# A change to a kernel

A Trainium2 kernel in raw Bass. Each change is traced through the code before it is run; then its result is given, and at the end why.

## The inputs

The reference program's inputs, by name, type and shape:

~~~text
x: float32 [12500, 128]
src: int32 [200000]
dst: int32 [200000]
edge_weight: float32 [200000]
L0_gnn_W: float32 [1, 128]
L1_gnn_W_n: float32 [4, 128, 64]
L1_gnn_a_src: float32 [4, 64]
L1_gnn_a_dst: float32 [4, 64]
L1_gnn_mlp_W1: float32 [256, 256]
L1_gnn_mlp_b1: float32 [256]
L1_gnn_mlp_W2: float32 [256, 128]
L1_gnn_mlp_b2: float32 [128]
L2_gnn_W: float32 [128, 128]
L2_gnn_b: float32 [128]
L3_gnn_We1: float32 [257, 128]
L3_gnn_be1: float32 [128]
L3_gnn_We2: float32 [128, 128]
L3_gnn_be2: float32 [128]
L3_gnn_Wu1: float32 [256, 128]
L3_gnn_bu1: float32 [128]
L3_gnn_Wu2: float32 [128, 128]
L3_gnn_bu2: float32 [128]
L3_gnn_gamma: float32 [128]
L3_gnn_beta: float32 [128]
~~~

## The kernel

This version passes the check below. Parts that the changes do not touch are left out, as marked.

~~~python
from contextlib import ExitStack
import concourse.bass as bass
from concourse import mybir
F32 = mybir.dt.float32
BF16 = mybir.dt.bfloat16
I32 = mybir.dt.int32
U8 = mybir.dt.uint8
ALU = mybir.AluOpType
ACT = mybir.ActivationFunctionType
AX = mybir.AxisListType
P = 128
N = 12500
F = 128
# ... lines 14 to 17 left out
NP = NT * P
# ... lines 19 to 24 left out
RANKS = N + 4 * P + 4
# ... lines 26 to 29 left out
DRANKS = NP + 2 * P
BIG = 1.0e30
SEED = 1597463007.0
RING = 8
APART = 6
FETCHED = ([NB * b + NB - 1 for b in range(3, 96, APART)], [NB * b + NB - 1 for b in range(6, 96, APART)])
DEEP = 3
# ... lines 37 to 43 left out
def prog(nc, a, out, stop=99, debug=False):
# ... lines 45 to 57 left out
    t3_d = dram("t3_d", (NP, F), F32)
    xp_d = dram("xp_d", (DRANKS, XR), F32)
    bd_d = dram("bd_d", (DRANKS, F), F32)
# ... lines 61 to 63 left out
    with ExitStack() as top:
        def sb(name, shape, dt=F32, ctx=top):
            return ctx.enter_context(nc.sbuf_tensor(name, shape, dt))
# ... lines 67 to 75 left out
        s_far = [top.enter_context(nc.semaphore(f"s_far{i}")) for i in range(DEEP)]
# ... lines 77 to 80 left out
        num = dict(grank=sb("grank", [P, NT], I32, first), gnode=sb("gnode", [P, NT], I32, first), degn=sb("degn", [P, NT], F32, first),
# ... lines 82 to 84 left out
        s_g = [top.enter_context(nc.semaphore(f"s_ring{i}")) for i in range(RING)]
        s_in = [top.enter_context(nc.semaphore(f"s_in{i}")) for i in range(3)]
        consts = dict(s_g=s_g, landed=[0] * RING, s_in=s_in, come=[0] * 3, s_far=s_far, far=[0] * DEEP, iota=iota, iotap=iotap, ident=ident, ones=ones, eps=eps,
                      idx=idx, lr=lr, regs=regs, lrf=lrf, hi=hi, lo=lo, wb=wb, num=num)
        d = dict(pen=pen_d, rowpen=rowpen_d, lrrow=lrrow_d, wcol=wcol_d, x=t0_d[:, 0:F],
                 deg=deg_d, lrn=lrn_d, far=far_d, t1=t1_d, t2=t2_d, t3=t3_d, xp=xp_d, bd=bd_d)
        with ExitStack() as ctx:
            acc = sb("acc0", [P, 1, RANKS], F32, ctx)
            with nc.psum_tensor("hist", [NT, P], F32) as hist:
                with ExitStack() as ring:
                    rows = sb("rows0", [P, 32, 4, W0], F32, ring)
                    tables = dict(wcol=wcol_d, pen=pen_d, rowpen=rowpen_d, lrrow=lrrow_d, base=base_d, rel=rel_d, qbase=qbase_d,
                                  t0=t0_d, bd=bd_d, xp=xp_d)
                    prepare(nc, sb, acc, rows, wn, vs, consts, a, tables)
                    if stop <= 0:
                        return
                    for i, n in enumerate((16, 16, 16, 16, 8)):
                        consts["landed"][i] += 16 * n
                    edge_soft(nc, sb, 1, t0_d, acc, hist, dict(consts, rows=rows), d)
                    for i, n in enumerate((32, 32, 20, 20, 19)):
                        consts["landed"][i + 3] += 16 * n
                if debug:
                    dump(nc, acc[:, :, :].rearrange("p a r -> p (a r)"), dram("acc0_d", (P, RANKS), F32))
                if stop <= 1:
                    return
                node0(nc, sb, acc, wn, vs, consts, a, d)
        first.close()
        if stop <= 2:
            return
        big = sb("big", [P, 2, RANKS])
        edge_soft(nc, sb, H, t1_d, big, None, dict(consts, dn=dn, dinv=dinv, gout=gout), d)
        if debug:
            dump(nc, big[:, :, :].rearrange("p a r -> p (a r)"), dram("acc1_d", (P, 2 * RANKS), F32))
        if stop <= 3:
            return
        node1(nc, sb, big, dn, dinv, gout, consts, a, d)
        w = {n: sb(f"w_{n}", shape, dt) for n, shape, dt in (
            ("we", [P, 2, F], F32), ("be", [P, F], F32), ("bet", [P, F], F32), ("wu", [P, 2, F], F32), ("wu2", [P, F], F32),
            ("gam", [P, F], F32), ("V", [P, F], F32), ("wg", [P, F], F32), ("bg", [P, F], F32), ("bu1", [P, 1], F32), ("v9", [9, F], BF16), ("b3", [3, 4, F], BF16),
            ("one3", [3, P], BF16))}
        consts["flist"] = sb("flist", [33, max(map(len, FETCHED)) * P], I32)
        edge_light(nc, sb, "sum", t2_d, big, dict(consts, dn=dn, w=w, a=a), d)
# ... lines 127 to 133 stand in the diff
        c[n] for n in ("ident", "iota", "iotap", "ones", "idx", "lr", "regs", "lrf", "hi", "lo", "wb"))
    full, QT = (B - 1) * EB, NB // 4
    CT, NC = 14, 7
    assert NT == CT * NC and 4 * GX + 4 * CT <= 4 * 32
    flat = rows[:, :, :, :].rearrange("p g t f -> p (g t) f")
    with ExitStack() as ctx:
        def s(name, shape, dt=F32):
            return sb(name, shape, dt, ctx)
        def sem(name):
            return ctx.enter_context(nc.semaphore(name))
        scratch = [acc[0:B, 0, k * EB:(k + 1) * EB] for k in range(6)]
        srci, srcf, dsti, dstf, wrow, hif = scratch
        hii, cum, start, rel = srci, srci, dsti, dstf
        srci, hii, dsti = srci.bitcast(I32), hii.bitcast(I32), dsti.bitcast(I32)
        xw = acc[:, 0, EB:2 * EB].rearrange("p (t f) -> p t f", f=F)
        lof = s("lof", [B, EB])
        ii, ip = s("ii", [P, P], I32), s("ip", [P, 1], I32)
        tri = s("tri", [P, P])
        prevl, nextf = s("prevl", [B, 1], I32), s("nextf", [B, 1], I32)
        pl = s("pl", [B, 2])
        pen = s("pen", [B, NB, P + 1])
        rowpen = s("rowpen", [B, 2, NB])
        bf, off = s("bf", [B, NB]), s("off", [B, 1])
# ... lines 157 to 199 left out
        def _(e):
# ... lines 201 to 203 left out
            e.dma_start(*main(dsti, a["dst"])).then_inc(s_dst, 16)
            last_rows(e, dsti, a["dst"], s_dst)
            x = a["dst"]
# ... lines 207 to 237 left out
        def _(e):
            e.wait_ge(s_src, 48)
            e.dma_start(wb[:, :], a["L0_gnn_W"][0:1, :].broadcast_to([P, F])).then_inc(s_x[0], 16)
# ... lines 241 to 247 left out
            for k in range(4 * QT):
                m, q = divmod(k, QT)
                e.wait_ge(s_tp, QT + k + 1)
                e.copy((wcol, hi, lo, lrf)[m][:, :, 4 * q:4 * q + 4], tp[k % 2][:, :, 0:B].rearrange("p t b -> p b t")).then_inc(s_ev, 1)
# ... lines 252 to 292 left out
        def _(e):
# ... lines 294 to 329 left out
            e.tensor_tensor_scan(cum, start, zp.broadcast_to([B, EB]), 0.0, ALU.add, ALU.max)
# ... lines 331 to 339 left out
            e.tensor_tensor(rel.rearrange("b (t e) -> b t e", e=P), ct, c0.unsqueeze(2).broadcast_to([B, NB, P]), ALU.subtract)
# ... lines 341 to 352 left out
            e.tensor_tensor(ri[:, :].rearrange("b (q j) -> b q j", j=4), bq,
                            bq[:, :, 0:1].broadcast_to([B, QT, 4]), ALU.subtract)
            e.drain().then_inc(s_made, 1)
            def score(x, n):
                e.tensor_tensor(xw[:, 0:n, :], x[:, :, 0:F], wbp.unsqueeze(1).broadcast_to([P, n, F]), ALU.mult)
# ... lines 358 to 379 left out
    for i, n in enumerate((3, 7, 3)):
        c["come"][i] += 16 * n
def dump(nc, src, dst):
    with nc.semaphore("s_dump" + dst.tensor.name) as s, nc.Block() as block:
        @block.sync
        def _(e):
            e.dma_start(dst, src).then_inc(s, 16)
            e.wait_ge(s, 16)
def load_values(nc, engine, ap, most):
    _, v = nc.values_load_multi_w_load_instructions(ap, engines=(engine,), min_val=0, max_val=most,
                                                    skip_runtime_bounds_check_because="no rank is above N")
    return v
def edge_light(nc, sb, mode, table, acc, c, d):
    mlp = mode == "mlp"
    NR, NS, ND, NW = RING, 4, 4, 2
    PE, DVE, SP = mybir.EngineType.PE, mybir.EngineType.DVE, mybir.EngineType.SP
    NQ = NB // 4
    with ExitStack() as ctx:
        def s(name, shape, dt=F32):
            return sb(f"{name}_{mode}", shape, dt, ctx)
        def ps(name, shape):
            return ctx.enter_context(nc.psum_tensor(f"{name}_{mode}", shape, F32))
        def sem(name):
            return ctx.enter_context(nc.semaphore(f"{name}_{mode}"))
        rows = s("rows", [P, NR, 4, F])
        idx, lr, regs = c["idx"], c["lr"], c["regs"]
        lanes = ([], FETCHED[1]) if mlp else FETCHED
# ... lines 407 to 413 stand in the diff
            w = s("w", [P, B, NB])
            crowb = s("crowb", [P, F])
            dw = s("dw", [P, ND, 4, F])
            ST = s("ST", [P, 2, 4, P])
            pre = [ps(f"pre{i}", [P, 4, P]) for i in range(2)]
            s_base = sem("s_base")
            s_edge = [sem(f"s_edge{i}") for i in range(NW)]
            s_dw = [sem(f"s_dw{i}") for i in range(ND)]
            s_st, s_ex, s_pre, s_gelu = sem("s_st"), sem("s_ex"), sem("s_pre"), sem("s_gelu")
        else:
            we2, we2T = s("we2", [P, F]), s("we2T", [P, F])
            be2, be9, betc, buc = s("be2", [P, 1]), s("be9", [P, 9]), s("betc", [P, 1]), s("buc", [P, 1])
            bu2, be3 = s("bu2", [3, F]), s("be3", [3, F])
            v9, v9r, v9p = s("v9", [9, F]), s("v9r", [9, F]), s("v9p", [9, 3, F], BF16)
            mask, degf, deg = s("mask", [9, 6]), s("degf", [NT, P]), s("deg", [NT, 3, P], BF16)
            pw = ps("pw", [P, 4, P])
            s_w, s_dd, s_p, s_pv = sem("s_w"), sem("s_dd"), sem("s_p"), sem("s_pv")
            many = [len(tiles) for tiles in lanes]
            fcol, fidx = s("fcol", [P, sum(many)]), s("fidx", [sum(many), P], I32)
            px = ps("px", [P, P])
            s_fx = sem("s_fx")
        flist = c["flist"]
        frow = [s(f"frow{q}", [P, DEEP, F]) for q in range(2)]
        s_far, before = [c["s_in"], c["s_far"]], [list(c["come"]), list(c["far"])]
# ... lines 438 to 443 left out
        def rows_of(e, engine, q, k, p, n):
            r0 = load_values(nc, engine, flist[32 * q:32 * q + 1, k * P + p:k * P + p + n], N * F * 4)
            for i in range(n):
                e.dma_start(frow[q][p + i:p + i + 1, k % DEEP, :].bitcast(U8), byte[:, bass.ds(r0[i], F * 4)]
                            ).then_inc(s_far[q][k % DEEP], 16)
        def fetch(e, engine, q):
            for k, t in enumerate(lanes[q]):
                if k >= DEEP:
                    e.wait_ge(s_mm, lanes[q][k - DEEP] // 4 + 1)
                for p in range(0, P, 16):
                    rows_of(e, engine, q, k, p, 16)
# ... lines 455 to 459 left out
        def _(e):
            if not mlp:
                a, wt = c["a"], c["w"]
                row = lambda n, k: a[n].rearrange("(o f) -> o f", o=1).broadcast_to([k, F])
# ... lines 464 to 466 left out
                e.dma_start(wt["we"][:, :, :], a["L3_gnn_We1"][0:2 * F, :].rearrange("(k p) j -> p k j", p=P)).then_inc(s_w, 16)
# ... lines 468 to 472 left out
                for t, n, k in ((wt["be"], "L3_gnn_be1", P), (wt["bet"], "L3_gnn_beta", P), (wt["gam"], "L3_gnn_gamma", P),
# ... lines 474 to 490 left out
            e.dma_start(crowb[:, :], c["crow"].broadcast_to([P, F])).then_inc(s_base, 16)
            e.dma_start(w[:, :, :].rearrange("p b t -> p (b t)"), d["wcol"]).then_inc(s_base, 16)
            for g in range(GR):
                b, q = divmod(g, NQ)
                if q == 0:
                    if b >= NW:
                        e.wait_ge(s_ex, (b - NW + 1) * NQ)
                    e.dma_start(lrb[:, b % NW, :], d["lrrow"][b:b + 1, :].broadcast_to([P, EB])).then_inc(s_edge[b % NW], 16)
# ... lines 499 to 501 left out
                for j in range(SIZE[g]):
                    e.dma_start(dw[:, g % ND, j, :], d["dst"][bass.ds(r0[4 * q + j], P), :]).then_inc(s_dw[g % ND], 16)
# ... lines 504 to 516 left out
        if not mlp and many[1]:
# ... lines 518 to 521 left out
        if mlp:
            @block.scalar
            def _(e):
                for g in range(GR):
# ... lines 526 to 529 left out
                    if 0 <= k < len(lanes[1]) and step * 6 < P:
                        rows_of(e, mybir.EngineType.Activation, 1, k, 6 * step, min(6, P - 6 * step))
        @block.tensor
        def _(e):
            e.wait_ge(s_init, 1)
            if not mlp:
# ... lines 536 to 555 left out
            def place(g, r0):
# ... lines 557 to 560 left out
                if mlp:
# ... lines 562 to 565 left out
                for j in range(SIZE[g]):
                    x = rows[:, g % NR, j, :]
                    if not mlp and 4 * g + j in lane:
                        n, k = lane[4 * g + j]
                        e.wait_ge(s_far[n][k % DEEP], before[n][k % DEEP] + 16 * P * (k // DEEP + 1))
                        x = frow[n][:, k % DEEP, :]
                    last = e.matmul(pn[g % 2][:, bass.ds(r0[j], P)], x, S[:, g % NS, j, :],
                                    start=False, stop=(j == SIZE[g] - 1))
                last.then_inc(s_mm, 1)
            lag = 1 if mlp else 0
            if mlp:
                expand(0)
            for i in range(GR + lag):
                g = i - lag
                if mlp and i + 1 < GR:
                    expand(i + 1)
                if g < 0:
                    continue
                b, q = divmod(g, NQ)
                if q == 0:
                    r0 = load_values(nc, PE, regs[REL:REL + 1, b * NB:(b + 1) * NB], 3 * P)
                place(g, r0[4 * q:4 * q + 4])
        @block.vector
        def _(e):
            e.tensor_copy(iop[:, 0, :], c["iota"][:, :])
# ... lines 591 to 596 stand in the diff
                for q in range(2 if many[1] else 1):
                    f0, f1 = q * many[0], q * many[0] + many[q]
                    b0 = lanes[q][0] // NB
                    e.tensor_scalar(fcol[:, f0:f1], idx[:, b0:b0 + APART * (many[q] - 1) + 1:APART, NB - 1].bitcast(I32), float(F * 4), None, ALU.mult)
                e.drain().then_inc(s_fx, 1)
                e.wait_ge(s_fx, 2)
                e.tensor_copy(fidx[:, :], px[0:sum(many), :])
                e.drain().then_inc(s_fx, 1)
                wt = c["w"]
                e.wait_ge(s_w, 16 * 14)
                e.tensor_copy(be9[:, :], be2[:, :].broadcast_to([P, 9]))
                e.wait_ge(s_p, 1)
                e.tensor_copy(we2T[:, :], pw[:, 0, :])
                e.tensor_copy(degf[:, :], pw[0:NT, 3, :])
                e.drain().then_inc(s_pv, 1)
                e.memset(wt["one3"][:, :], 1.0)
                p9 = c["iotap"][0:9, 0:1]
                e.tensor_scalar(mask[:, 0:1], p9, 3.0, None, ALU.is_lt)
                e.tensor_scalar(mask[:, 2:3], p9, 6.0, None, ALU.is_ge)
                for i in range(3):
                    e.tensor_scalar(mask[:, 3 + i:4 + i], p9, float(i), None, ALU.is_equal)
                e.drain()
                e.tensor_tensor(mask[:, 1:2], mask[:, 0:1], mask[:, 2:3], ALU.add)
# ... lines 620 to 661 left out
            def hot(g):
                b, q = divmod(g, NQ)
                if g >= NS:
                    e.wait_ge(s_mm, g - NS + 1)
                n = SIZE[g]
                e.tensor_tensor(S[:, g % NS, 0:n, :], iop[:, 0, :].unsqueeze(1).broadcast_to([P, n, P]),
                                lr[:, b, 4 * q:4 * q + n].unsqueeze(2).broadcast_to([P, n, P]),
                                ALU.is_equal).then_inc(s_S, 1)
            def finish(g):
                sg, ng = gathered(g)
                e.wait_ge(sg, ng)
                b, q = divmod(g, NQ)
                for j in range(SIZE[g]):
                    t = 4 * q + j
                    x = rows[:, g % NR, j, :]
                    if 4 * g + j in lane:
                        n, k = lane[4 * g + j]
                        e.wait_ge(s_far[n][k % DEEP], before[n][k % DEEP] + 16 * P * (k // DEEP + 1))
                        x = frow[n][:, k % DEEP, :]
                    e.scalar_tensor_tensor(rows[:, g % NR, j, :], iop[:, 1, :], w[:, b, t:t + 1], x, ALU.mult, ALU.add)
                e.wait_ge(s_ex, g + 1)
                e.drain()
                v = rows[:, g % NR, 0:SIZE[g], :]
                e.tensor_tensor(v, v, pre[g % 2][:, 0:SIZE[g], :], ALU.add).then_inc(s_pre, 1)
            def add(g, r0):
                e.drain()
# ... lines 688 to 693 stand in the diff
                spread(1)
            hot(0)
            for i in range(GR + lag):
                if i + 1 < GR:
                    hot(i + 1)
                if mlp and i < GR:
# ... lines 700 to 705 stand in the diff
                if g % 16 == 0:
                    most = min(16, GR - g)
                    r0 = load_values(nc, DVE, regs[QB:QB + 1, g:g + most], N)
                add(g, r0[g % 16])
            e.drain()
    for k in range(0 if mlp else len(FETCHED[0])):
        c["come"][k % DEEP] += 16 * P
    for k in range(len(FETCHED[1])):
        c["far"][k % DEEP] += 16 * P
    for g in range(GR):
        c["landed"][g % NR] += 16 * sum(4 * g + j not in FETCHED[1] + ([] if mlp else FETCHED[0]) for j in range(SIZE[g]))
CHAIN = ("score", "scoreT", "scan1", "row1", "scanI", "col1", "scan2", "row2", "scanJ", "col2", "scan3", "exp",
         "sum1", "row3", "scanT", "col3", "sum2", "row4", "scanK", "col4", "norm", "wT", "wc")
def edge_soft(nc, sb, heads, table, acc, hist, c, d):
    gat = heads > 1
    GB, last_sizes = (8, [7]) if gat else (16, [8, 8, 8, 5, 5, 5])
    TB = 4 * GB
    sizes = [GB] * ((GR - sum(last_sizes)) // GB) + last_sizes
    NBAT = len(sizes)
    first = [sum(sizes[:b]) for b in range(NBAT)]
    batch = [b for b in range(NBAT) for _ in range(sizes[b])]
    assert len(batch) == GR
# ... lines 728 to 735 left out
    PE, DVE, SP = mybir.EngineType.PE, mybir.EngineType.DVE, mybir.EngineType.SP
    ident, ones, idx, lr, regs = c["ident"], c["ones"], c["idx"], c["lr"] if heads > 1 else c["lrf"], c["regs"]
    with ExitStack() as ctx:
        def s(name, shape, dt=F32):
            return sb(f"{name}_h{heads}", shape, dt, ctx)
        def ps(name, shape):
            return ctx.enter_context(nc.psum_tensor(f"{name}_h{heads}", shape, F32))
        def sem(name):
            return ctx.enter_context(nc.semaphore(f"{name}_h{heads}"))
        rows = s("rows", [P, NR, 4, width]) if gat else c["rows"]
        early = 0 if gat else GX
        S = s("S", [P, NS, 4, P])
# ... lines 748 to 770 left out
        pn = [ps(f"pn{i}", [P, blocks, 512]) for i in range(2)]
        iop = ps("iop", [P, P + 1])
        small = ps("small", [P, 512])
        scT, rp, cp, ap = small[:, 0:P], small[0:1, P:2 * P], small[:, 2 * P:2 * P + 1], small[:, 2 * P + 8:2 * P + 8 + blocks]
        wp = ps("wp", [P, 2, TB * heads])
        if gat:
# ... lines 777 to 779 left out
            ex = ps("ex", [P, TB, 3, H])
# ... lines 781 to 784 left out
        else:
# ... lines 786 to 792 left out
            nump = ps("np", [P, 512])
# ... lines 794 to 819 left out
        def _(e):
            for b in range(NBAT):
                n, have, t0 = count[b], fetched[b], 4 * first[b]
                if gat:
                    for k in range(0, have, LB):
# ... lines 825 to 828 left out
                        e.dma_start(lrb[:, m % 2, :], d["lrrow"].rearrange("(o b) e -> o (b e)", o=1)[:, m * LB * P:(m + 1) * LB * P]
                                    .broadcast_to([P, LB * P])).then_inc(s_lrb[m % 2], 16)
# ... lines 831 to 863 left out
        def _(e):
# ... lines 865 to 877 left out
            def weights(b):
                R = count[b] * heads
                e.wait_ge(s_chain, at(b, "wT"))
                e.copy(wc[:, b % 2, 0:R], wp[:, b % 2, 0:R])
# ... lines 882 to 892 left out
            for i in range(-STEPS, GR):
# ... lines 894 to 896 left out
                for b, step in stages(i):
                    if step == 0:
                        caps(b)
                    if step == 0 and b == 0 and not gat:
                        e.wait_ge(s_init, 1)
                        for k in range(0, RANKS, 512):
                            n = min(512, RANKS - k)
                            last = e.copy(acc[:, 0, k:k + n], zb[:, 0:n])
# ... lines 905 to 912 left out
        def _(e):
# ... lines 914 to 965 left out
            def clear(g):
                if g >= 2:
                    e.wait_ge(s_add, g - 1)
                for k in range(blocks):
                    e.matmul(pn[g % 2][:, k, :], zb[:, 0:P], zb[:, :], start=True, stop=False)
                e.wait_ge(s_S, g + 1)
                e.wait_ge(s_sca, g + 1)
                if gat:
                    e.wait_ge(s_scv, g + 1)
# ... lines 975 to 986 left out
            def number():
# ... lines 988 to 994 left out
                for k, t in enumerate((cnt, pos, node)):
                    last = e.transpose(nump[:, P + 8 + k * NT:P + 8 + (k + 1) * NT], t[:, :], ident[0:NT, 0:NT])
                last.then_inc(s_off, 1)
            for i in range(-AHEAD if gat else -STEPS, GR):
# ... lines 999 to 1001 left out
                if i >= 0:
# ... lines 1003 to 1005 left out
                    clear(i)
                    for j in range(min(2, SIZE[i])):
                        place(i, j, r0[4 * (i % 4) + j])
                for k, (b, step) in enumerate(todo):
# ... lines 1010 to 1022 left out
        def _(e):
            e.tensor_copy(iop[:, 0:P], c["iota"][:, :])
            e.tensor_copy(iop[:, P:P + 1], c["iotap"][:, 0:1])
            e.memset(zb[:, :], 0.0)
            if gat:
                e.memset(acc[:, :, :], 0.0)
# ... lines 1029 to 1050 left out
            def chain_first(b, step):
# ... lines 1052 to 1054 left out
                if step == 0:
# ... lines 1056 to 1058 left out
                    if not gat and b == GX // GB and GX % GB:
# ... lines 1060 to 1062 left out
                        e.tensor_tensor(xw[:, 0:n0, :], x[:, :, 0:F], c["wb"][:, :].unsqueeze(1).broadcast_to([P, n0, F]), ALU.mult)
# ... lines 1064 to 1172 left out
            def hot(g):
# ... lines 1174 to 1177 left out
                e.tensor_tensor(S[:, g % NS, 0:n, :], iop[:, 0:P].unsqueeze(1).broadcast_to([P, n, P]),
                                lr[:, b16, t:t + n].unsqueeze(2).broadcast_to([P, n, P]),
                                ALU.is_equal).then_inc(s_S, 1)
            def halves(g):
# ... lines 1182 to 1185 left out
                e.tensor_tensor(ho[:, g % 2, 0:n, :], iop[:, 0:NT].unsqueeze(1).broadcast_to([P, n, NT]),
                                c["hi"][:, b16, t:t + n].unsqueeze(2).broadcast_to([P, n, NT]), ALU.is_equal)
                e.tensor_tensor(lo[:, g % 2, 0:n, :], iop[:, 0:P].unsqueeze(1).broadcast_to([P, n, P]),
                                c["lo"][:, b16, t:t + n].unsqueeze(2).broadcast_to([P, n, P]), ALU.is_equal).then_inc(s_ho, 1)
            def number():
                n = c["num"]
                e.tensor_scalar(ntri[:, :], c["iota"][0:NT, :], c["iotap"][0:NT, 0:1], None, ALU.is_gt)
                e.tensor_scalar(node[:, :], c["iotap"][0:NT, 0:1].broadcast_to([NT, P]), float(P), None, ALU.mult)
# ... lines 1194 to 1223 left out
                for k, x in enumerate(("degn", "grank", "gnode")):
                    e.tensor_copy(n[x][:, :], nump[:, P + 8 + k * NT:P + 8 + (k + 1) * NT])
            def scale(g):
# ... lines 1227 to 1229 left out
                for j in range(SIZE[g] - own_tiles(g), SIZE[g]):
                    t = 4 * (g - first[b]) + j
                    v = rows[:, g % NR, j, 0:H * DH].rearrange("p (h d) -> p h d", h=H)
                    w = wp[:, b % 2, t * heads:(t + 1) * heads].unsqueeze(2).broadcast_to([P, H, DH])
                    last = e.tensor_tensor(v, v, w, ALU.mult)
                last.then_inc(s_scv, 1)
            def spread(g):
# ... lines 1237 to 1243 left out
                e.tensor_tensor(ST[:, g % 2, 0:n, :].rearrange("p t e -> p (t e)"), lrb[:, m % 2, k:k + n * P],
                                iop[:, P:P + 1].broadcast_to([P, n * P]), ALU.is_equal).then_inc(s_st, 1)
            def add(g, r0):
# ... lines 1247 to 1250 left out
                if g == first[batch[g]]:
                    v = acc[:, :, bass.ds(r0, 1)]
                    e.tensor_tensor(v, v, alpha[:, :].unsqueeze(2), ALU.mult)
                    e.drain()
                w = acc[:, :, bass.ds(r0, 4 * P)]
# ... lines 1256 to 1289 left out
UNITS = -(-NT // 4)
def unit(u):
    return 4 * u, min(4, NT - 4 * u)
# ... lines 1293 to 1297 left out
        last = e.bn_aggr(mv[:, j, :], st[:, j, :])
# ... lines 1299 to 1303 left out
def node0(nc, sb, acc, wn, vs, c, a, d):
    ACTE = mybir.EngineType.Activation
    ident = c["ident"]
    with ExitStack() as ctx:
        def s(name, shape, dt=F32):
            return sb(f"n0_{name}", shape, dt, ctx)
        def ps(name, shape):
            return ctx.enter_context(nc.psum_tensor(f"n0_{name}", shape, F32))
        def sem(name):
            return ctx.enter_context(nc.semaphore(f"n0_{name}"))
        U4, NX = [P, 4, F], 5
        rb, grank, gnode, degn = (c["num"][n] for n in ("rb", "grank", "gnode", "degn"))
        warm = s("warm", [P, 1])
        xi = [s(f"xi{i}", U4) for i in range(3)]
        lr = [s(f"lr{i}", [P, 4 * P], BF16) for i in range(3)]
        Es, Ar, y = [s(f"Es{i}", U4) for i in range(2)], [s(f"Ar{i}", U4) for i in range(2)], [s(f"y{i}", U4) for i in range(2)]
        xT, win = [s(f"xT{i}", U4) for i in range(2)], [s(f"win{i}", U4) for i in range(2)]
# ... lines 1321 to 1325 left out
        pa, pe, pt = ps("pa", U4), ps("pe", U4), ps("pt", U4)
        ph = ps("ph", [P, 4, 512])
# ... lines 1328 to 1330 left out
        s_win, s_A, s_Ar, s_Es, s_E, s_y, s_dev, s_rs, s_n, s_T, s_xT, s_H, s_sd, s_tab, s_row = (
            sem(n) for n in ("s_win", "s_A", "s_Ar", "s_Es", "s_E", "s_y", "s_dev", "s_rs", "s_n", "s_T", "s_xT", "s_H", "s_sd", "s_tab", "s_row"))
# ... lines 1333 to 1336 left out
        def load_lr(e, u):
            t, n = unit(u)
            e.dma_start(lr[u % 3][:, 0:n * P], d["lrn"].rearrange("(o t) p -> o (t p)", o=1)[:, t * P:(t + n) * P]
                        .broadcast_to([P, n * P])).then_inc(s_in[u % 3], 16)
# ... lines 1341 to 1371 left out
        def _(e):
# ... lines 1373 to 1389 left out
            def turn(u):
# ... lines 1391 to 1396 left out
                last.then_inc(s_T, 1)
            def table(u):
# ... lines 1399 to 1403 left out
                for j in range(n):
                    e.matmul(ph[:, j, 0:H * DH], xT[u % 2][:, j, :], wn[:, :, :].rearrange("p h d -> p (h d)"), start=True, stop=True)
                    last = e.matmul(ph[:, j, H * DH:H * DH + 2 * H], xT[u % 2][:, j, :], vs[:, :], start=True, stop=True)
# ... lines 1407 to 1417 left out
        def _(e):
            e.activation(warm[:, :], c["eps"][:, :], ACT.Sqrt, bias=c["eps"][:, 0:1])
            def window(u):
# ... lines 1421 to 1424 left out
                for j in range(n):
                    last = e.copy(win[u % 2][:, j, :], acc[:, 0, bass.ds(r0[j], P)])
# ... lines 1427 to 1440 left out
            def turned(u):
                n = unit(u)[1]
                e.wait_ge(s_T, u + 1)
                if u >= 2:
                    e.wait_ge(s_H, u - 1)
                e.copy(xT[u % 2][:, 0:n, :], pt[:, 0:n, :]).then_inc(s_xT, 1)
            def fill(u):
                n = unit(u)[1]
                e.wait_ge(s_H, u + 1)
                if u >= 2:
                    e.wait_ge(s_o[u % 2], 16 * (u // 2))
                e.copy(tab[u % 2][:, 0:n, 0:W1 - 1], ph[:, 0:n, 0:W1 - 1]).then_inc(s_tab, 1)
            window(0)
            for i in range(UNITS + 4):
# ... lines 1455 to 1460 left out
                if 0 <= i - 4 < UNITS:
                    fill(i - 4)
# ... lines 1463 to 1465 left out
        def _(e):
# ... lines 1467 to 1492 left out
            def scores(u):
# ... lines 1494 to 1498 left out
                e.tensor_copy(o[:, 0:n, W1 - 1:W1], grank[:, t:t + n].unsqueeze(2))
                xo = xs[u % NX]
                e.tensor_copy(xo[:, 0:n, F + 6:F + 7], degn[:, t:t + n].unsqueeze(2))
                e.tensor_copy(xo[:, 0:n, F + 7:F + 8], gnode[:, t:t + n].unsqueeze(2))
# ... lines 1503 to 1524 left out
def node1(nc, sb, big, dn, dinv, gout, c, a, d):
    ident = c["ident"]
    with ExitStack() as ctx:
        def s(name, shape, dt=F32):
            return sb(f"n1_{name}", shape, dt, ctx)
        def ps(name, shape):
            return ctx.enter_context(nc.psum_tensor(f"n1_{name}", shape, F32))
        def sem(name):
            return ctx.enter_context(nc.semaphore(f"n1_{name}"))
        U4, FL = [P, 4, F], [P, 4 * P]
        w1, w2, b1 = s("w1", [P, 2, 2 * F]), s("w2", [P, 2, F]), s("b1", [P, 2])
        b2 = s("b2", [P, F])
        xi = [s(f"xi{i}", U4) for i in range(3)]
        cc = [s(f"cc{i}", [P, 2, 4 * P]) for i in range(2)]
        hid = [s(f"hid{i}", [P, 2, 4 * P]) for i in range(2)]
        y, t2 = [s(f"y{i}", U4) for i in range(2)], [s(f"t2{i}", U4) for i in range(2)]
        st, mv = s("st", [P, 4, 6]), [s(f"mv{i}", [P, 4, 2]) for i in range(2)]
        dev, rs, nm = ([s(f"{x}{i}", [P, 4, 1]) for i in range(2)] for x in ("dev", "rs", "nm"))
        ph = [ps(f"ph{i}", [P, 2, 4 * P]) for i in range(2)]
        po = [ps(f"po{i}", U4) for i in range(2)]
        pt = [ps(f"pt{i}", U4) for i in range(2)]
# ... lines 1546 to 1548 left out
        s_cc, s_H, s_hid, s_O, s_y, s_dev, s_rs, s_n, s_T, s_self, s_t2 = (
            sem(n) for n in ("s_cc", "s_H", "s_hid", "s_O", "s_y", "s_dev", "s_rs", "s_n", "s_T", "s_self", "s_t2"))
# ... lines 1551 to 1556 left out
        def _(e):
# ... lines 1558 to 1561 left out
            e.dma_start(b2[:, :], a["L1_gnn_mlp_b2"].rearrange("(o f) -> o f", o=1).broadcast_to([P, F])).then_inc(s_w2, 16)
# ... lines 1563 to 1578 left out
        def _(e):
# ... lines 1580 to 1602 left out
            def turn(u):
# ... lines 1604 to 1609 left out
                last.then_inc(s_T, 1)
# ... lines 1611 to 1618 left out
        def _(e):
            def positive(u):
# ... lines 1621 to 1623 left out
                e.activation(cc[u % 2][:, :, 0:n * P], big[:, :, t * P:(t + n) * P], ACT.Relu).then_inc(s_cc, 1)
# ... lines 1625 to 1628 left out
            def normal(u):
                t, n = unit(u)
                e.wait_ge(s_rs, u + 1)
                for j in range(n):
                    last = e.activation(big[:, 0, (t + j) * P:(t + j + 1) * P], y[u % 2][:, j, :], ACT.Identity,
# ... lines 1634 to 1645 left out
            def begin(u):
                t, n = unit(u)
                e.wait_ge(s_T, u + 1)
                e.copy(big[:, 1, t * P:(t + n) * P].rearrange("p (t r) -> p t r", r=P), pt[u % 2][:, 0:n, :]).then_inc(s_self, 1)
# ... lines 1650 to 1662 left out
        def _(e):
            e.wait_ge(s_w2, 32)
            def settle(u):
# ... lines 1666 to 1670 left out
                e.tensor_tensor(y[u % 2][:, 0:n, :], x, b2[:, :].unsqueeze(1).broadcast_to([P, n, F]), ALU.add)
# ... lines 1672 to 1681 left out
            def weigh(u):
                t, n = unit(u)
                e.wait_ge(s_n, u + 1)
                if u >= 2:
                    e.wait_ge(s_T, u - 1)
                    e.wait_ge(s_o[u % 2], 16 * (u // 2))
                e.tensor_tensor(t2[u % 2][:, 0:n, :], big[:, 0, t * P:(t + n) * P].rearrange("p (t f) -> p t f", f=F),
                                dinv[:, t:t + n].unsqueeze(2).broadcast_to([P, n, F]), ALU.mult).then_inc(s_t2, 1)
# ... lines 1690 to 1695 left out
                    weigh(i - 2)
    for i in range(3):
        c["come"][i] += 16 * len(range(i, UNITS, 3))
SIZES3 = (1, 2, 3, 3, 3, 3, 3, 3, 2, 2)
CHUNKS = [range(sum(SIZES3[:k]), sum(SIZES3[:k + 1])) for k in range(len(SIZES3))]
LEAD = 2
assert CHUNKS[-1][-1] + 1 == UNITS
def chunk(k):
    return CHUNKS[k] if 0 <= k < len(CHUNKS) else range(0)
def tiles(units):
    return 4 * units[0] if len(units) else 0, min(NT, 4 * units[-1] + 4) if len(units) else 0
def node2(nc, sb, big, dinv, w, c, a, d):
    ident = c["ident"]
    with ExitStack() as ctx:
        def s(name, shape, dt=F32):
            return sb(f"n2_{name}", shape, dt, ctx)
        def ps(name, shape):
            return ctx.enter_context(nc.psum_tensor(f"n2_{name}", shape, F32))
        def sem(name):
            return ctx.enter_context(nc.semaphore(f"n2_{name}"))
        U4 = [P, 4, F]
        z, xT, ta, tb = ([s(f"{x}{i}", U4) for i in range(2)] for x in ("z", "xT", "ta", "tb"))
        st, mv = s("st", [P, 4, 6]), s("mv", [P, NT, 2])
# ... lines 1719 to 1725 stand in the diff
        block = ctx.enter_context(nc.Block(no_gpsimd_drain=True))
        def rows_of(u):
            t, n = unit(u)
            return big[:, 0, t * P:(t + n) * P].rearrange("p (t f) -> p t f", f=F)
        @block.sync
        def _(e):
            for u in range(UNITS):
                t, n = unit(u)
                e.wait_ge(s_ta, u + 1)
                e.wait_ge(s_tb, u + 1)
                for table, tile in ((d["t3"], ta), (d["bd"], tb)):
                    e.dma_start(table[t * P:(t + n) * P, :].rearrange("(t p) f -> p t f", p=P), tile[u % 2][:, 0:n, :]
                                ).then_inc(s_o[u % 2], 16)
            for i in range(2):
                e.wait_ge(s_o[i], 32 * len(range(i, UNITS, 2)))
        @block.gpsimd
        def _(e):
            def clear(u):
                t, n = unit(u)
                e.wait_ge(s_A, u + 1)
                e.memset(big[:, 1, t * P:(t + n) * P], 0.0)
            def inverse(k):
                u = min(2 * k + 1, UNITS - 1)
                t0, t1 = 8 * k, min(NT, 8 * k + 8)
                n = t1 - t0
                y, v, h, q = rs[:, t0:t1, :], ve[:, 0:n, :], half[:, 0:n, :], sq[:, 0:n, :]
                e.wait_ge(s_y, u + 1)
                e.tensor_scalar(v, mv[:, t0:t1, 1:2], 1e-5, None, ALU.add)
                e.drain()
                e.tensor_copy(bits[:, 0:n, :], v.bitcast(I32))
                e.tensor_scalar(h, v, -0.5, None, ALU.mult)
                e.drain()
                e.tensor_scalar(y.bitcast(I32), bits[:, 0:n, :], -0.5, SEED, ALU.mult, ALU.add)
                for _ in range(3):
                    e.drain()
                    e.tensor_tensor(q, y, y, ALU.mult)
                    e.drain()
                    e.tensor_tensor(q, q, h, ALU.mult)
                    e.drain()
                    e.tensor_scalar(q, q, 1.5, None, ALU.add)
                    e.drain()
                    e.tensor_tensor(y, y, q, ALU.mult)
                e.drain()
                e.tensor_tensor(q, mv[:, t0:t1, 0:1], y, ALU.mult)
# ... lines 1770 to 1782 stand in the diff
            def project(u):
                t, n = unit(u)
                if u >= 2:
                    e.wait_ge(s_z, u - 1)
                for j in range(n):
                    last = e.matmul(pa[u % 2][:, j, :], big[:, 1, (t + j) * P:(t + j + 1) * P], w["wg"][:, :], start=True, stop=True)
                last.then_inc(s_A, 1)
            def turn(u):
                t, n = unit(u)
                e.wait_ge(s_n, u + 1)
                if u >= 2:
                    e.wait_ge(s_xT, u - 1)
                for j in range(n):
                    last = e.transpose(pt[u % 2][:, j, :], big[:, 0, (t + j) * P:(t + j + 1) * P], ident[:, :])
                last.then_inc(s_T, 1)
            def table(u):
                n = unit(u)[1]
                e.wait_ge(s_xT, u + 1)
                if u >= 2:
# ... lines 1802 to 1809 stand in the diff
                if i + 1 < UNITS:
                    project(i + 1)
                if 0 <= i - 5 < UNITS:
                    table(i - 5)
                if 0 <= i - 4 < UNITS:
                    turn(i - 4)
        @block.scalar
        def _(e):
            def bend(u):
                n = unit(u)[1]
                e.wait_ge(s_z, u + 1)
                e.activation(z[u % 2][:, 0:n, :], z[u % 2][:, 0:n, :], ACT.Gelu).then_inc(s_zg, 1)
            def normal(u):
                t, n = unit(u)
                e.wait_ge(s_rs, u // 2 + 1)
                for j in range(t, t + n):
                    v = big[:, 0, j * P:(j + 1) * P]
                    last = e.activation(v, v, ACT.Identity, scale=rs[:, j, :], bias=nm[:, j, :])
                last.then_inc(s_n, 1)
            def turned(u):
                n = unit(u)[1]
                e.wait_ge(s_T, u + 1)
                if u >= 2:
                    e.wait_ge(s_G, u - 1)
                e.copy(xT[u % 2][:, 0:n, :], pt[u % 2][:, 0:n, :]).then_inc(s_xT, 1)
            def fill(u):
                n = unit(u)[1]
# ... lines 1837 to 1843 stand in the diff
                if 0 <= i - 4 < UNITS:
                    normal(i - 4)
                if i < UNITS:
                    bend(i)
                if 0 <= i - 5 < UNITS:
                    fill(i - 5)
        @block.vector
        def _(e):
            def message(u):
                t, n = unit(u)
                e.wait_ge(s_A, u + 1)
                for j in range(n):
                    last = e.scalar_tensor_tensor(z[u % 2][:, j, :], pa[u % 2][:, j, :], dinv[:, t + j:t + j + 1],
                                                  w["bg"][:, :], ALU.mult, ALU.add)
                last.then_inc(s_z, 1)
            def settle(u):
                t, n = unit(u)
                v = rows_of(u)
                e.wait_ge(s_zg, u + 1)
# ... lines 1863 to 1879 stand in the diff
                    message(i)
# ... lines 1881 to 1887 stand in the diff
    with ExitStack() as ctx:
        def s(name, shape, dt=F32):
            return sb(f"n3_{name}", shape, dt, ctx)
        def ps(name, shape):
            return ctx.enter_context(nc.psum_tensor(f"n3_{name}", shape, F32))
        def sem(name):
            return ctx.enter_context(nc.semaphore(f"n3_{name}"))
        U4 = [P, 4, F]
        dg = [s(f"dg{i}", [9, 4 * P], BF16) for i in range(3)]
        xT, uT = [s(f"xT{i}", [P, 4 * P]) for i in range(2)], [s(f"uT{i}", [P, 4 * P]) for i in range(2)]
        y, z = [s(f"y{i}", U4) for i in range(12)], [s(f"z{i}", U4) for i in range(12)]
        st = s("st", [P, 2 * NT, 6])
        rs, nm = s("rs", [P, 2 * NT, 1]), s("nm", [P, 2 * NT, 1])
        ve, bits, sq, far, mid, own = (s(x, [P, 8 * max(SIZES3), 1]) for x in ("ve", "bits", "sq", "far", "mid", "own"))
        pt, pu, po = ([ps(f"{x}{i}", [P, 4 * P]) for i in range(2)] for x in ("pt", "pu", "po"))
        s_in, come = c["s_in"], list(c["come"])
        s_o = [sem(f"s_o{i}") for i in range(4)]
        s_T, s_xT, s_U, s_uT, s_O, s_y, s_rs, s_n, s_res = (
            sem(n) for n in ("s_T", "s_xT", "s_U", "s_uT", "s_O", "s_y", "s_rs", "s_n", "s_res"))
        block = ctx.enter_context(nc.Block(no_gpsimd_drain=True))
        def sent(upto):
            i = upto % 12 // 3
            return s_o[i], 16 * sum(unit(k)[1] for k in range(upto + 1) if k % 12 // 3 == i)
        def count(k):
# ... lines 1912 to 1946 left out
        def _(e):
            def turn(u):
# ... lines 1949 to 1951 left out
                for j in range(n):
                    last = e.transpose(pt[u % 2][:, j * P:(j + 1) * P], big[:, 0, (t + j) * P:(t + j + 1) * P], ident[:, :])
                last.then_inc(s_T, 1)
            def hidden(u):
# ... lines 1956 to 1959 left out
                e.matmul(pu[u % 2][:, 0:n], w["V"][:, :], big[:, 1, t * P:t * P + n], start=True, stop=False)
# ... lines 1961 to 1963 left out
                e.matmul(pu[u % 2][:, 0:n], w["wu"][:, 0, :], xT[u % 2][:, 0:n], start=False, stop=True).then_inc(s_U, 1)
# ... lines 1965 to 1983 left out
        def _(e):
            def turned(u):
                n = unit(u)[1] * P
                e.wait_ge(s_T, u + 1)
                if u >= 2:
                    e.wait_ge(s_U, u - 1)
                e.copy(xT[u % 2][:, 0:n], pt[u % 2][:, 0:n]).then_inc(s_xT, 1)
# ... lines 1991 to 2029 left out
        def _(e):
            def rows_of(u):
                t, n = unit(u)
                return big[:, 0, t * P:(t + n) * P].rearrange("p (t f) -> p t f", f=F)
            def settle(u):
                t, n = unit(u)
                e.wait_ge(s_O, u + 1)
                e.tensor_tensor(y[u % 12][:, 0:n, :], rows_of(u), po[u % 2][:, 0:n * F].rearrange("p (t f) -> p t f", f=F),
# ... lines 2038 to 2043 left out
            def second(u):
# ... lines 2045 to 2051 left out
                e.tensor_tensor(v1, v1, w["gam"][:, :].unsqueeze(1).broadcast_to(bc), ALU.mult)
                e.drain()
                e.tensor_tensor(v2, v1, rows_of(u), ALU.add)
# ... lines 2055 to 2058 left out
            def inverse(k):
                n = count(k) + count(k - 1)
                m = slot(k, False)
                y, v, b, q, x = rs[:, m:m + n, :], ve[:, 0:n, :], bits[:, 0:n, :], sq[:, 0:n, :], st[:, m:m + n, :]
                e.drain()
                e.tensor_tensor(far[:, 0:n, :], x[:, :, 1:2], x[:, :, 4:5], ALU.subtract)
                e.tensor_tensor(own[:, 0:n, :], x[:, :, 2:3], x[:, :, 5:6], ALU.add)
                e.tensor_tensor(mid[:, 0:n, :], x[:, :, 1:2], x[:, :, 4:5], ALU.add)
                e.drain()
                e.tensor_tensor(q, far[:, 0:n, :], far[:, 0:n, :], ALU.mult)
                e.drain()
                e.scalar_tensor_tensor(v, q, F / 4.0, own[:, 0:n, :], ALU.mult, ALU.add)
                e.drain()
                e.tensor_scalar(v, v, 1.0 / F, 1e-5, ALU.mult, ALU.add)
                e.drain()
                e.tensor_copy(b, v.bitcast(I32))
                e.drain()
                e.tensor_scalar(y.bitcast(I32), b, -0.5, SEED, ALU.mult, ALU.add)
                for _ in range(3):
                    e.drain()
                    e.tensor_tensor(q, y, y, ALU.mult)
                    e.drain()
                    e.scalar_tensor_tensor(q, q, -0.5, v, ALU.mult, ALU.mult)
                    e.drain()
                    e.scalar_tensor_tensor(y, q, 1.5, y, ALU.add, ALU.mult)
                e.drain()
                e.scalar_tensor_tensor(nm[:, m:m + n, :], mid[:, 0:n, :], -0.5, y, ALU.mult, ALU.mult)
                e.drain().then_inc(s_rs, 1)
            for k in range(len(CHUNKS) + 1):
# ... lines 2088 to 2092 left out
                inverse(k)
    for i in range(3):
        c["come"][i] += 48 * len(range(i, UNITS, 3))
_INS = ["x", "src", "dst", "edge_weight", "L0_gnn_W", "L1_gnn_W_n", "L1_gnn_a_src", "L1_gnn_a_dst",
        "L1_gnn_mlp_W1", "L1_gnn_mlp_b1", "L1_gnn_mlp_W2", "L1_gnn_mlp_b2", "L2_gnn_W", "L2_gnn_b",
        "L3_gnn_We1", "L3_gnn_be1", "L3_gnn_We2", "L3_gnn_be2", "L3_gnn_Wu1", "L3_gnn_bu1", "L3_gnn_Wu2",
# ... lines 2099 to 2121 left out
~~~

## The check

Each version is built for the chip and then run in the instruction-level simulator with its race detector on. The run must end, and the outputs must be finite and agree with the reference within bounds. A version can fail by a data race, a semaphore race, a deadlock, NaN or inf, wrong values, a read of memory that it has not written, or a refusal by the build. The simulator fills memory that was never written with NaN and refuses most reads of bytes that still belong to an earlier tile.

## Change 1, to the kernel above

~~~diff
--- before.py
+++ after.py
@@ -127,7 +127,7 @@
         node2(nc, sb, big, dinv, w, consts, a, d)
         if stop <= 5:
             return
-        edge_light(nc, sb, "mlp", t3_d, big, dict(consts, crow=a["L3_gnn_We1"][2 * F:2 * F + 1, :]), dict(d, dst=bd_d))
+        edge_light(nc, sb, "mlp", t3_d, big, dict(consts, bet=w["bet"], crow=a["L3_gnn_We1"][2 * F:2 * F + 1, :]), dict(d, dst=bd_d))
         node3(nc, sb, big, gout, w, consts, a, d, out)
 def prepare(nc, sb, acc, rows, wn, vs, c, a, d):
     ident, iota, iotap, ones, idx, lr, regs, lrf, hi, lo, wb = (
@@ -407,7 +407,7 @@
         lane = {t: (q, k) for q, tiles in enumerate(lanes) for k, t in enumerate(tiles)}
         S = s("S", [P, NS, 4, P])
         zb = s("zb", [P, 512], BF16)
-        iop = ps("iop", [P, 2, P])
+        iop = ps("iop", [P, 3, P])
         pn = [ps(f"pn{i}", [P, 512]) for i in range(2)]
         if mlp:
             lrb = s("lrb", [P, NW, EB], U8)
@@ -591,6 +591,7 @@
             if mlp:
                 e.wait_ge(s_base, 32)
                 e.tensor_copy(iop[:, 1, :], crowb[:, :])
+                e.tensor_copy(iop[:, 2, :], c["bet"][:, :])
             e.memset(zb[:, :], 0.0)
             e.drain().then_inc(s_init, 1)
             if not mlp:
@@ -688,6 +689,10 @@
                 e.wait_ge(s_mm, g + 1)
                 w = acc[:, 1, bass.ds(r0, 4 * P)]
                 e.tensor_tensor(w, w, pn[g % 2][:, :], ALU.add).then_inc(s_add, 1)
+            def shift(u):
+                t, n = unit(u)
+                v = acc[:, 0, t * P:(t + n) * P].rearrange("p (t f) -> p t f", f=F)
+                e.tensor_tensor(v, v, iop[:, 2, :].unsqueeze(1).broadcast_to([P, n, F]), ALU.add)
             lag = 2 if mlp else 1
             if mlp:
                 spread(0)
@@ -700,6 +705,8 @@
                     finish(i)
                 if mlp and i + 2 < GR:
                     spread(i + 2)
+                if mlp and i % 15 == 8 and i // 15 < UNITS:
+                    shift(i // 15)
                 g = i - lag
                 if g < 0:
                     continue
@@ -1719,7 +1726,7 @@
         rs, nm = s("rs", [P, NT, 1]), s("nm", [P, NT, 1])
         ve, half, bits, sq = (s(x, [P, 8, 1]) for x in ("ve", "half", "bits", "sq"))
         pa, pt = [ps(f"pa{i}", U4) for i in range(2)], [ps(f"pt{i}", U4) for i in range(2)]
-        pga, pgb = [ps(f"pga{i}", U4) for i in range(2)], [ps(f"pgb{i}", U4) for i in range(2)]
+        pg = [ps(f"pg{i}", [P, 4, 2, F]) for i in range(2)]
         s_o = [sem(f"s_o{i}") for i in range(2)]
         s_A, s_z, s_zg, s_y, s_rs, s_n, s_T, s_xT, s_G, s_ta, s_tb = (
             sem(n) for n in ("s_A", "s_z", "s_zg", "s_y", "s_rs", "s_n", "s_T", "s_xT", "s_G", "s_ta", "s_tb"))
@@ -1770,13 +1777,10 @@
                 e.drain()
                 e.tensor_scalar(nm[:, t0:t1, :], q, -1.0, None, ALU.mult)
                 e.drain().then_inc(s_rs, 1)
-            for i in range(UNITS + 1):
-                if i < UNITS:
-                    clear(i)
-                if i >= 2 and i % 2 == 0:
-                    inverse(i // 2 - 1)
-                if i == UNITS and i % 2 == 1:
-                    inverse(i // 2)
+            for k in range(-(-UNITS // 2)):
+                inverse(k)
+            for u in range(UNITS):
+                clear(u)
             e.drain()
         @block.tensor
         def _(e):
@@ -1802,8 +1806,8 @@
                     e.wait_ge(s_ta, u - 1)
                     e.wait_ge(s_tb, u - 1)
                 for j in range(n):
-                    for k, o in enumerate((pga, pgb)):
-                        last = e.matmul(o[u % 2][:, j, :], xT[u % 2][:, j, :], w["we"][:, k, :], start=True, stop=True)
+                    last = e.matmul(pg[u % 2][:, j, :, :].rearrange("p k f -> p (k f)"), xT[u % 2][:, j, :],
+                                    w["we"][:, :, :].rearrange("p k f -> p (k f)"), start=True, stop=True)
                 last.then_inc(s_G, 1)
             project(0)
             for i in range(UNITS + 5):
@@ -1837,7 +1841,7 @@
                 e.wait_ge(s_G, u + 1)
                 if u >= 2:
                     e.wait_ge(s_o[u % 2], 32 * (u // 2))
-                e.copy(ta[u % 2][:, 0:n, :], pga[u % 2][:, 0:n, :]).then_inc(s_ta, 1)
+                e.copy(ta[u % 2][:, 0:n, :], pg[u % 2][:, 0:n, 0, :]).then_inc(s_ta, 1)
             for i in range(UNITS + 5):
                 if 0 <= i - 5 < UNITS:
                     turned(i - 5)
@@ -1863,17 +1867,12 @@
                 e.tensor_tensor(v, z[u % 2][:, 0:n, :], v, ALU.add)
                 e.drain()
                 moments(e, v, st, mv[:, t:t + n, :], n).then_inc(s_y, 1)
-            def shift(u):
-                n = unit(u)[1]
-                v = rows_of(u)
-                e.wait_ge(s_T, u + 1)
-                e.tensor_tensor(v, v, w["bet"][:, :].unsqueeze(1).broadcast_to([P, n, F]), ALU.add)
             def fill(u):
                 n = unit(u)[1]
                 e.wait_ge(s_G, u + 1)
                 if u >= 2:
                     e.wait_ge(s_o[u % 2], 32 * (u // 2))
-                e.tensor_tensor(tb[u % 2][:, 0:n, :], pgb[u % 2][:, 0:n, :], w["be"][:, :].unsqueeze(1).broadcast_to([P, n, F]),
+                e.tensor_tensor(tb[u % 2][:, 0:n, :], pg[u % 2][:, 0:n, 1, :], w["be"][:, :].unsqueeze(1).broadcast_to([P, n, F]),
                                 ALU.add).then_inc(s_tb, 1)
             for i in range(UNITS + 5):
                 if i < UNITS:
@@ -1881,7 +1880,6 @@
                 if 0 <= i - 1 < UNITS:
                     settle(i - 1)
                 if 0 <= i - 5 < UNITS:
-                    shift(i - 5)
                     fill(i - 5)
 def node3(nc, sb, big, gout, w, c, a, d, out):
     ident = c["ident"]
~~~

### Trace

1. The hunks in order.
 - Call of `edge_light(..."mlp")`: adds key `bet=w["bet"]`.
 - `iop`: PSUM [P,2,P] becomes [P,3,P], 1024 to 1536 bytes.
 - Vector setup: copies `c["bet"]` to `iop[:, 2, :]`.
 - `shift(u)` is added in `edge_light`: DVE read and write of `acc[:, 0, ...]`, called at `i % 15 == 8`.
 - node2: `pga`/`pgb` (four tensors of [P,4,F]) become two `pg` of [P,4,2,F].
 - node2 gpsimd: all `inverse(k)` first, then all `clear(u)`.
 - node2 `table`: one 256-column matmul per tile instead of two of 128.
 - ACT `fill` reads `pg[..., 0, :]`; DVE `fill` reads `pg[..., 1, :]`.
 - DVE `shift` leaves node2, with its wait on `s_T`.

2. `bet`: who writes it before the copy? The "sum" pass loads `wt["bet"]` from "L3_gnn_beta" with increments on `s_w`, and its DVE does `e.wait_ge(s_w, 16 * 14)`. The tile lives outside both passes and node2 formerly read it directly. The new copy is two blocks later under the right key. Closed.

3. `iop`: 3*128*4 = 1536 bytes, within a 2 KiB bank. The copy into row 2 stands before `e.drain().then_inc(s_init, 1)`, so the first `shift` on the same queue sees drained data. The operand `iop[:, 2, :].unsqueeze(1)` is the only PSUM input of its `tensor_tensor`; `v` is SBUF. This is legal for VectorE. In "sum" mode row 2 is neither written nor read in the printed lines.

4. Do all units get shifted? UNITS = ceil(98/4) = 25. Trips: i=8 gives u=0, i=188 gives u=12, i=368 gives u=24 with tiles 96 and 97. GR must exceed 366 for the loop of GR+2 trips to reach it. NB is a multiple of 4. Six scratch slices of EB fit in RANKS = 13016, so NB is at most 16. NB=16 puts the last fetched tile at 16*93+15 = 1503, in group 375. The value of NB itself is in a left-out line; the batch sums (39 plus multiples of 16, 7 plus multiples of 8) agree with 391 groups. The calls stand before `if g < 0: continue`, so lag skips none. Each unit is shifted once.

5. Does another access touch `acc[:, 0]` in the mlp pass? `add` uses `acc[:, 1, ...]`, `finish` uses `rows`, and the gathers take `t3_d` and `bd_d` from DRAM. ACT's in-place `normal` and PE's `turn` in node2 end with that block. node3 reads the shifted rows after the final `e.drain()` of the DVE program. Neighbours on DVE, `finish`, `spread` and `add`, share no bytes with `shift`. The removed `s_T` wait is implied for `fill` by `s_G`, since `table(u)` waits for `s_xT`, which follows `s_T`. Nothing remains here.

6. Gpsimd order: can it lock? `inverse(0)` waits for `s_y >= 2`, fed by DVE `settle`, which needs `s_zg` from ACT `bend`, then `s_z`, `s_A` and PE `project`. None waits for `clear`. Middle: k=6 waits for 14 with tiles 48..55. Last: k=12 takes u = min(25,24) = 24, waits for 25, tiles 96..97. ACT `normal(u)` needs `s_rs >= u//2+1`; u=24 needs 13, and 13 increments come. `clear(u)` then waits for `s_A >= u+1`, so `project(u)` has finished reading `big[:, 1]`. The closing `e.drain()` stands after the clears. No cycle.

7. PSUM space and the matmul. `pg` is 4*2*128*4 = 4096 bytes, two banks; two of them make four. `pa` and `pt` take four, so all eight banks are used, as before. Output of tile j starts at 1024*j: j=0 and 1 in the first bank, j=2 and 3 in the second, and none crosses. The moving operand `w["we"]` as (k f) is contiguous, 256 columns, below 512. Each matmul has `start=True`, which clears bits over the whole bank, but none accumulates, and data of neighbours stays. The values are those of the two former matmuls.

8. Reuse of `pg[u % 2]`: `table(u)` waits for `s_ta >= u-1` and `s_tb >= u-1`, hence both readers of u-2 have finished. u=2 waits for 1 and 1; u=24 waits for 23 and 23. PE against the readers of the same buffer is ordered.

9. Readers against each other. ACT: `e.wait_ge(s_G, u + 1)`, then `e.copy(ta..., pg[u % 2][:, 0:n, 0, :])`. DVE: `e.wait_ge(s_G, u + 1)`, then `tensor_tensor(tb..., pg[u % 2][:, 0:n, 1, :], ...)`. Is there an order between the two? For u=0 both pass at `s_G = 1`. For u=12 both pass at 13, with `s_o[0] >= 32*6` also waited for by both. ACT's fill gives only `s_ta`, DVE's only `s_tb`, and neither engine waits for the other's. Before, these reads were in `pga` and `pgb`, separate banks. Now they have disjoint columns of the same banks on the same 128 partitions: for n=4 each read sweeps both banks, starting from the first.

10. Do disjoint columns or read-only access save it? The Trainium skill's PSUM page counts ScalarE and VectorE reading one bank and quadrant together as a collision, disjoint columns included, with wrong data in most colliding reads. Both engines start on the same increment, so overlap is the expected case unless one is still held by earlier work: ACT runs `turned`, `normal` and `bend`, DVE `message` and `settle`. No semaphore excludes overlap for any of the 25 units.

11. Could a conflict rule be too coarse here? `edge_soft` keeps both halves of `wp` in one tensor that ACT copies and DVE reads, but the waits around `scale` are left out, so nothing is settled by it. Whether the detector counts read against read remains the uncertain point.

12. Weighing. Space, shapes, `bet`, coverage of `shift` and the gpsimd order hold up. The unordered ACT and DVE reads of `pg[u % 2]` are the one fault that printed lines show, met first at u=0. The forecast is a PSUM bank conflict there; if reads are not counted against reads, the version would give the same values as before.

Verdict before the run: it fails with a data race (chance of passing: 42 in 100).

### Result

The version failed with a data race.

~~~text
PsumBankConflict: PSUM bank conflict (core 0): Activation READ(n2_pg0) and the earlier DVE READ(n2_pg0) both use PSUM bank 4, partitions 0-31, and nothing orders them: the earlier instruction is DVE instruction #7824 and engine Activation is only synchronized with DVE instructions through #7814.
Prior Instruction I-134316 : DVE TensorTensor wait:S[n2_s_G]>=1 out=[dt.float32@n2_tb0_set:[[512, 128], [1, 512]]] in=[dt.float32@n2_pg0_set+128:[[1024, 128], [256, 4], [1, 128]], dt.float32@w_be_set:[[128, 128], [0, 4], [1, 128]]] op=AluOpType.add  update:S[n2_s_tb]++1
Current Instruction I-133929 : ACT TensorCopy wait:S[n2_s_G]>=1 out=[dt.float32@n2_ta0_set:[[512, 128], [1, 512]]] in=[dt.float32@n2_pg0_set:[[1024, 128], [256, 4], [1, 128]]]  update:S[n2_s_ta]++1
~~~

## Trying a fix

Step 9 found this fault. The current instruction is ACT's copy of `n2_pg0` into `ta`, the prior one DVE's add at `+128` into `tb`, both at `n2_s_G>=1`, so u=0 in bank 4. DVE #7824 lies past #7814. ACT must wait for `s_tb`; the merged matmul can stay.

~~~diff
--- before.py
+++ after.py
@@ -1842,4 +1842,5 @@
                 if u >= 2:
                     e.wait_ge(s_o[u % 2], 32 * (u // 2))
+                e.wait_ge(s_tb, u + 1)
                 e.copy(ta[u % 2][:, 0:n, :], pg[u % 2][:, 0:n, 0, :]).then_inc(s_ta, 1)
             for i in range(UNITS + 5):
~~~

`s_tb` reaches u+1 only when DVE's read of `pg[u % 2]` is complete, which orders the pair for all 25 units. DVE's `fill(u)` needs PE's `table(u)` and ACT's `turned(u)`, which precedes ACT's `fill(u)`, plus stores of u-2; none needs `s_ta >= u + 1`, so no cycle arises. The remaining risk is a fault hidden in the later "mlp" pass, where `shift` and the third `iop` row meet left-out lines. That risk is small. Chance of passing: 88 in 100.

The patched version passed the check.

The run confirms that ordering the two reads of `pg[u % 2]` clears the check, and the check found no fault in the "mlp" pass; the patched version was not run on a chip. The patch cures the fault and keeps the merged matmul, but gives up the overlap of the two reads. "ACT must wait for `s_tb`" is too strong: a wait by DVE's `fill` for `s_ta` would order them too.

## Why change 1 failed

Two engines may not touch one PSUM bank and quadrant unordered, reads included; the Trainium skill's PSUM page gives the rule. Before the change, `pga` and `pgb` each filled a 2 KiB bank, so the two reads never shared one. The page measured error 1004 and mostly wrong data for ScalarE against VectorE reads, so on a chip the tables would likely come out wrong (not run).

The trace in hindsight. The forecast was right. Step 9 decided it, and step 10 added that reads at disjoint columns count. The result settles the doubt of step 11, "Whether the detector counts read against read": it does. Step 4 rested on a left-out line for NB and inferred 391 groups; steps 3 and 5 speak only for printed lines. The patched version passed with those parts of the change in place.

To carry over. When a change, such as a merge of PSUM tensors, makes two different engines access one bank and 32-partition quadrant, check that waits order their accesses, reads against reads included; a common wait on the producer does not, and disjoint columns do not help.
